# A change to a kernel

A Trainium2 kernel in raw Bass. Each change is traced through the code before it is run; then its result is given, and at the end why.

## The inputs

From the reference program:

~~~python
kernel_name = 'mk_sandwich_d1_jaxref_r8_a1e629'
~~~

The reference program's inputs, by name, type and shape:

~~~text
L0_attn_x: float32 [4, 256, 256]
L0_attn_Wq: float32 [256, 256]
L0_attn_Wk: float32 [256, 256]
L0_attn_Wv: float32 [256, 256]
L0_attn_Wo: float32 [256, 256]
L0_ffn_ln1_w: float32 [256]
L0_ffn_ln2_w: float32 [256]
L0_ffn_Wq: float32 [256, 4096]
L0_ffn_Wk: float32 [256, 512]
L0_ffn_Wv: float32 [256, 512]
L0_ffn_Wo: float32 [4096, 256]
L0_ffn_Wr: float32 [256, 32]
L0_ffn_expert_bias: float32 [32]
L0_ffn_Wg: float32 [32, 256, 128]
L0_ffn_Wu: float32 [32, 256, 128]
L0_ffn_Wd: float32 [32, 128, 256]
L0_ffn_Wsg: float32 [256, 128]
L0_ffn_Wsu: float32 [256, 128]
L0_ffn_Wsd: float32 [128, 256]
~~~

## The kernel

This version passes the check below. Parts that the changes do not touch are left out, as marked.

~~~python
from contextlib import ExitStack
import numpy as np
import concourse.bass as bass
from concourse import mybir
F32 = mybir.dt.float32
F32R = mybir.dt.float32r
BF16 = mybir.dt.bfloat16
ALU = mybir.AluOpType
ACT = mybir.ActivationFunctionType
AX = mybir.AxisListType.X
PART = 128
NB, SEQ, D = 4, 256, 256
NC = D // PART
NTT = SEQ // PART
NT = NB * NTT
# ... lines 16 to 18 left out
HPI, PAIRS = 8, 4
PCOLS = PART + SEQ
A_HEADS, A_DH = 16, 16
A_ITS = NB * A_HEADS // HPI
A_QKV = 3 * HPI * A_DH
STACK = 64
KV, DH = 4, 128
B_ITS = NB * KV
# ... lines 27 to 31 left out
NE, TOPK, FF = 32, 8, 128
EW = 2 * NC * FF + D
def wait(eng, sem, value):
    if isinstance(value, int) and value <= 0:
        return
    eng.wait_ge(sem, value)
def three(nc, out, w_hi, w_lo, m_hi, m_lo, start, stop, skip=False):
    nc.tensor.matmul(out, w_lo, m_hi, start=start, stop=False, skip_group_check=skip)
    nc.tensor.matmul(out, w_hi, m_lo, start=False, stop=False, skip_group_check=skip)
    return nc.tensor.matmul(out, w_hi, m_hi, start=False, stop=stop, skip_group_check=skip)
# ... lines 42 to 51 left out
    def sb(self, name, shape, dt=F32, ctx=None):
        return (ctx or self.ctx).enter_context(self.nc.sbuf_tensor(self.tag + name, shape, dt))
    def sem(self, name, ctx=None):
        return (ctx or self.ctx).enter_context(self.nc.semaphore(self.tag + name))
class Norm:
# ... lines 57 to 76 left out
    def moments(self, dve, b, tile, arrived=None):
        nc = self.m.nc
        lo, hi = NTT * b, NTT * (b + 1)
# ... lines 80 to 104 left out
    def factors(self, dve, b):
        nc = self.m.nc
        lo, hi = NTT * b, NTT * (b + 1)
        dve.wait_ge(self.root_ready, b + 1)
        at = self.link(nc.vector.reciprocal(self.factor[:, :, lo:hi], self.den[:, :, lo:hi]))
# ... lines 110 to 123 left out
class Turn:
    def __init__(self, m, ctx, name, src, dst, banks=(0, 1, 2, 3), weight=None):
        self.m, self.src, self.dst, self.weight, self.banks = m, src, dst, weight, banks
# ... lines 127 to 130 left out
    def bank(self, b):
        return self.m.banks[:, self.banks[b], :].rearrange("p (c t) -> p c t", c=NC)
    def slot(self, b, part, c):
        at = b * SLOT + part * NC * SEQ + c * SEQ
# ... lines 135 to 168 left out
def prepare(m, dram):
    nc = m.nc
    m.tag = "pre_"
    with ExitStack() as ctx:
# ... lines 173 to 175 left out
        sem = lambda name: m.sem(name, ctx=ctx)
# ... lines 177 to 186 left out
        def w_slot(i, part):
# ... lines 188 to 191 left out
            half = m.a_wqkv[:, at:at + 2 * NC * A_QKV]
            return half.rearrange("p (g c n) -> p c g n", g=2, c=NC)[:, :, :, i * PART:(i + 1) * PART]
        @block.sync
        def _(sp):
            x = dram["x"].rearrange("b (t p) d -> p (b t) d", p=PART)
            for t in range(NT):
                sp.dma_start(m.x[:, t, :], x[:, t, :]).then_inc(x_loaded[t], 16)
            sp.dma_start(m.rope[:], dram["rope"]).then_inc(rope_loaded, 16)
# ... lines 200 to 202 left out
            sp.dma_start(m.wr_raw[:], dram["wr"].rearrange("(c p) e -> p c e", p=PART)).then_inc(wr_loaded, 16)
            sp.dma_start(m.bias[:], dram["expert_bias"].rearrange("(o e) -> o e", o=1)
                         .to_broadcast([PART, NE])).then_inc(tables_loaded, 16)
            for dst, src in group_weights(m, dram, 0):
                sp.dma_start(dst, src).then_inc(tables_loaded, 16)
            sp.wait_ge(tables_loaded, 16 * (3 + W_DMAS))
# ... lines 209 to 250 left out
        def act_weights(act, i):
            act.wait_ge(w_turned, i + 1)
            dst, src = w_views(i, 0)
            nc.scalar.activation(dst, src, ACT.Copy, scale=w_scale[i]).then_inc(w_hi, 1)
# ... lines 255 to 259 left out
        def _(act):
            for i, name in enumerate(("a_wq", "a_wk", "a_wv", "a_wo")):
# ... lines 262 to 272 left out
            nc.scalar.activation(m.wr[:, 0, :, :], m.wr_raw[:], ACT.Copy).then_inc(wr_hi, 1)
            act.wait_ge(rope_turned, 1)
            nc.scalar.activation(m.rope_t[:], w_bank(0), ACT.Copy)
        def dve_weights(dve, i):
# ... lines 277 to 279 left out
            for c in range(NC):
                last = nc.vector.scalar_tensor_tensor(
                    out=dst[:, c], in0=src[:, c], scalar=w_scale[i], in1=hi[:, c].bitcast(F32),
                    op0=ALU.mult, op1=ALU.subtract)
# ... lines 284 to 297 left out
class Attention:
    DRAIN = 5
    ITS = UNITS = 0
# ... lines 301 to 306 left out
        sb, sem = self.sb, self.sem
# ... lines 308 to 335 left out
    def sb(self, name, shape, dt=F32):
        return self.m.sb(name, shape, dt, ctx=self.ctx)
    def sem(self, name):
        return self.m.sem(name, ctx=self.ctx)
    COPIED = 3
    def src(self, it, part, c, t):
        at = part * NC * SEQ + c * SEQ + t * PART
# ... lines 343 to 354 left out
    def pe_scores(self, pe, it, p, P):
        nc, m = self.m.nc, self.m
        wait(pe, self.qt_ready, P + 1)
# ... lines 358 to 370 stand in the diff
        wait(pe, self.pt_ready, P)
        for h in range(2):
# ... lines 373 to 376 left out
    def stage(self, it, p, lag):
        P = PAIRS * it + p - lag
        if isinstance(P, int) and not 0 <= P < PAIRS * self.ITS:
# ... lines 380 to 383 left out
    def late_unit(self, it, p, units):
        if p == 0:
            known = isinstance(it, int) and not 0 < it < self.ITS
            return None if known or len(self.schedule[-1]) < 2 else (it, self.schedule[-1][1])
        return (it + 1, self.schedule[p - 1][1]) if units and len(self.schedule[p - 1]) > 1 else None
    def slot_pe(self, pe, it, p, units=True):
# ... lines 390 to 400 left out
        if u is not None:
# ... lines 402 to 404 left out
        if not self.LATE_NEXT and u is not None and len(self.schedule[p]) > 1:
            self.pe_unit(pe, it + 1, self.schedule[p][1])
    def act_exp(self, act, p, P):
        nc, m = self.m.nc, self.m
        wait(act, self.pt_full, P - PAIRS + 1)
        for h in range(2):
            wait(act, self.max_ready, 2 * P + 1 + h)
            for t in range(NTT):
                lo, width = t * PART, (t + 1) * PART
                k = 2 * h + t
                last = nc.scalar.activation(self.prob[:, p, h, lo:lo + width],
                                            m.s_ps[:, h, lo:lo + width], ACT.Exp,
# ... lines 417 to 419 left out
    def act_prob_t(self, act, p, P):
        wait(act, self.pt_full, P + 1)
        wait(act, self.pv_done, P - 1)
        self.m.nc.scalar.activation(self.prob_t[:, p % 2, 0, :], self.m.pt_ps[:, 0:2 * PCOLS],
                                    ACT.Copy).then_inc(self.pt_hi, 1)
    def slot_act(self, act, it, p, units=True):
# ... lines 426 to 436 left out
        if u is not None:
# ... lines 438 to 442 left out
    def dve_max(self, dve, p, P):
        nc, m = self.m.nc, self.m
        wait(dve, self.exp_done, 2 * P - 2)
        for h in range(2):
            wait(dve, self.s_full, 2 * P + 1 + h)
            for t in range(NTT):
                lo, width = t * PART, (t + 1) * PART
                last = nc.vector.tensor_reduce(self.negmax[:, p % 2, t, h:h + 1],
                                               m.s_ps[:, h, lo:lo + width], AX, ALU.max, negate=True)
            last.then_inc(self.max_ready, 1)
    def dve_normalise(self, dve, p, P):
# ... lines 454 to 459 left out
        for h in range(2):
            for t in range(NTT):
                lo, width = t * PART, (t + 1) * PART
                k = 2 * h + t
                row = self.prob[:, p, h, lo:lo + width]
                last = nc.vector.tensor_scalar(row, row, self.rsum[:, p, k:k + 1], None, ALU.mult)
        last.then_inc(self.prob_ready, 1)
    def pool_normalise(self, pool, p, P):
        wait(pool, self.rsum_ready, P + 1)
        rsum = self.rsum[:, p, :].rearrange("p (h t) -> p h t", h=2)
        for t in range(NTT):
            lo, width = t * PART, (t + 1) * PART
            rows = self.prob[:, p, :, lo:lo + width]
# ... lines 473 to 485 left out
    def slot_dve(self, dve, it, p, units=True):
# ... lines 487 to 502 left out
        if u is not None:
# ... lines 504 to 508 left out
    def run(self, eng, slot, middles, after=None):
        for it in range(2):
            for p in range(PAIRS):
                slot(eng, it, p)
        for first, last in middles:
            self.splitting = last <= self.ITS - NB
            with eng.Fori(first // self.UNROLL, last // self.UNROLL) as step:
# ... lines 516 to 519 left out
        for it in range(middles[-1][1], self.ITS):
            for p in range(PAIRS):
                slot(eng, it, p, units=it < self.ITS - 1)
        for k in range(self.DRAIN):
            P = PAIRS * self.ITS + k
# ... lines 525 to 527 left out
class AttentionA(Attention):
    ITS, UNITS = A_ITS, 4
# ... lines 530 to 533 left out
    def __init__(self, m, ctx):
        super().__init__(m, ctx, "a_")
        sb, sem = self.sb, self.sem
        self.src_t = sb("src_t", [PART, SLOT], F32R)
        self.qt = sb("qt", [PART, 2, 2, 2 * SEQ], F32R)
# ... lines 539 to 551 left out
    def q_stack(self, it, t, at, n):
        width = HPI * PART
        return self.m.q_stack[:, bass.ds((it % 2) * (NTT * width) + (t * width + at), n)]
    def slot_pool(self, pool, it, p, units=True):
# ... lines 556 to 564 left out
        at = part * 2 * NC * A_QKV + c * A_QKV
        return self.m.a_wqkv[:, bass.ds(group * (NC * A_QKV) + at, A_QKV)]
    def pe_unit(self, pe, it, u):
        nc, m = self.m.nc, self.m
        n = self.UNITS * it + u
        if u < NTT:
            self.wait_src(pe, it)
            wait(pe, self.unit_free, self.bank_free(it, n))
            for c in range(NC):
                last = three(nc, self.unit_bank(it, u)[:, 0:A_QKV], self.src(it, 0, c, u), self.src(it, 1, c, u),
# ... lines 575 to 587 left out
    def pe_queries_t(self, pe, it, p, P):
# ... lines 589 to 591 left out
        par = it % 2 if isinstance(it, int) else (self.parity + (p == 0)) % 2
        for h in range(2):
            at = (2 * p + h) * PART - (STACK if h else 0)
            for t in range(NTT):
                last = nc.tensor.transpose(m.qt_ps[:, h * SEQ + t * PART:h * SEQ + (t + 1) * PART],
                                           self.q_stack(par, t, at, PART).bitcast(F32), m.ident[:])
        last.then_inc(self.qt_full, 1)
    def pe_wait_keys(self, pe, it, p):
        if p % 2 == 0:
            wait(pe, self.kt_ready, 2 * it + p // 2 + 1)
    def keys(self, it, p, n):
# ... lines 603 to 610 stand in the diff
        if p == 0:
            wait(pe, self.v_ready, it + 1)
            wait(pe, self.o_ready, it)
        par = p % 2
        for h in range(2):
            head = 2 * p + h
            for k in range(NTT):
                width = SEQ - k * PART
                at = h * SEQ if k == 0 else 2 * SEQ + h * PART
                last = three(nc, m.o_ps[:, k * PART:SEQ],
                             self.v[:, 0, k, head, :], self.v[:, 1, k, head, :],
                             self.prob_t[:, par, 0, at:at + width], self.prob_t[:, par, 1, at:at + width],
                             head == 0 and k == 0, head == HPI - 1 and k == NTT - 1)
        last.then_inc(self.pv_done, 1)
    def pe_project(self, pe, it, p, P):
# ... lines 626 to 630 left out
        at = (it % 2) * D
        for t in range(NTT):
            last = three(nc, m.y_ps[:, t * D:(t + 1) * D],
# ... lines 634 to 636 left out
    def act_outputs(self, act, it, p, P):
# ... lines 638 to 641 left out
        self.m.nc.scalar.activation(self.ot[:, 0, :], self.m.o_ps[:, 0:SEQ],
                                    ACT.Copy).then_inc(self.o_hi, 1)
# ... lines 644 to 657 left out
    def act_values(self, act, it):
# ... lines 659 to 661 left out
        for t in range(NTT):
            row = self.values(it, t).rearrange("p (h d) -> p h d", h=HPI)
            last = nc.scalar.activation(self.v_view(0, t), row, ACT.Copy)
# ... lines 665 to 673 left out
    def act_queries(self, act, it, p, P):
        wait(act, self.qt_full, P + 1)
        wait(act, self.s_full, 2 * P - 2)
        self.m.nc.scalar.activation(self.qt[:, p % 2, 0, :], self.m.qt_ps[:],
                                    ACT.Copy).then_inc(self.qt_ready, 1)
# ... lines 679 to 689 left out
    def act_unit(self, act, it, u):
# ... lines 691 to 693 left out
        if u < NTT:
# ... lines 695 to 697 left out
            for src, dst in ((q, qs[:, :, 0:2, :]), (k, ks[:, :, 0:3:2, :])):
                twice = src.unsqueeze(2).to_broadcast([PART, HPI, 2, A_DH])
                last = nc.scalar.activation(dst, twice, ACT.Copy)
            last.then_inc(self.stack_hi, 1)
        else:
            wait(act, self.s_full, 2 * PAIRS * (it - 1))
            nc.scalar.activation(self.keys(it, 2 * (u - NTT), 2 * SEQ), self.unit_bank(it, u)[:],
                                 ACT.Copy).then_inc(self.kt_ready, 1)
# ... lines 706 to 720 left out
    def build(self, dram):
        nc, m = self.m.nc, self.m
        middles = ((2, self.ITS - 2),)
        block = self.ctx.enter_context(nc.Block())
        @block.sync
        def _(sp):
            def load(it, b):
                if not isinstance(it, int):
                    sp.wait_ge(self.unit_full, self.UNITS * (it - 1) + NTT)
                sp.dma_start(self.src_t[:].bitcast(F32), self.m.act_t[:, bass.ds(b * SLOT, SLOT)].bitcast(F32),
                             ).then_inc(self.src_loaded, 16)
            load(self.COPIED, 1)
            with sp.Fori(2, NB) as b:
                load(2 * b, b)
                load(2 * b + 1, b)
            sp.wait_ge(self.src_loaded, 16 * (self.ITS - self.COPIED))
# ... lines 737 to 754 left out
        def _(act):
            def split_weights(q):
                at = slice(q * WQUART, (q + 1) * WQUART)
                nc.scalar.activation(m.b_w[:, at], m.b_w_raw[:, at], ACT.Copy).then_inc(self.w_raw_hi, 1)
# ... lines 759 to 794 left out
            (raw_out, wo[:, bass.ds(g * HPI, HPI), :])]
class AttentionB(Attention):
    ITS = B_ITS
# ... lines 798 to 804 stand in the diff
        super().__init__(m, ctx, "b_")
        sb, sem = self.sb, self.sem
        self.w, self.w_raw = m.b_w, m.b_w_raw
        self.qt = sb("qt", [PART, PAIRS, 2, 2 * SEQ], F32R)
        work = sb("work", [PART, 6, 2 * SEQ])
        self.raw, self.swp, self.cos_part = (work[:, 2 * i:2 * i + 2, :] for i in range(3))
# ... lines 811 to 821 left out
        self.q_full = sem("q_full")
        self.raw_ready = sem("raw_ready")
        self.swapped = [sem(f"swapped{i}") for i in range(2)]
        self.cos_ready = sem("cos_ready")
# ... lines 826 to 843 left out
        at = (it // NB % 2) * (2 * B_W) + part * B_W + offset
        return self.w[:, at:at + n]
    def src(self, it, part, c, lo, n):
        at = self.batch(it) * SLOT + part * NC * SEQ + c * SEQ + lo
        return self.m.act_t[:, at:at + n]
    def q_bank(self, P):
        return self.m.o_ps if P == 1 else self.m.pj_ps
    def pe_queries(self, pe, P):
        nc, it, p = self.m.nc, P // PAIRS, P % PAIRS
# ... lines 853 to 858 stand in the diff
                at = c * B_QKV + (2 * p + h) * DH
                last = three(nc, out, self.w_at(it, 0, at, DH), self.w_at(it, 1, at, DH),
                             self.src(it, 0, c, 0, SEQ), self.src(it, 1, c, 0, SEQ), c == 0, c == NC - 1)
# ... lines 862 to 868 stand in the diff
        wait(sp, self.raw_ready, P + 1)
        wait(sp, self.q_added, P - 1)
        half = DH // 2
        for to, of in ((0, half), (half, 0)):
            sp.dma_start(self.swp[to:to + half, P % 2, :], self.raw[of:of + half, P % 2, :],
                         ).then_inc(self.swapped[P % 2], 16)
    def pairs_of(self, x, P):
        return x[:, P % 2, :].rearrange("p (h q) -> p h q", h=2)
# ... lines 877 to 885 stand in the diff
        wait(pool, self.swapped[P % 2], self.SWAPPED * (P // 2 + 1))
        sin = self.pairs_of(self.swp, P)
        nc.gpsimd.tensor_tensor(sin, sin, self.q_table(1), ALU.mult).then_inc(self.sin_ready, 1)
        wait(pool, self.cos_ready, P + 1)
        wait(pool, self.sin_ready, P + 1)
        total = self.cos_part[:, P % 2, :]
        nc.gpsimd.tensor_tensor(total, total, self.swp[:, P % 2, :], ALU.add).then_inc(self.q_added, 1)
    def act_queries(self, act, P):
        wait(act, self.q_added, P + 1)
        wait(act, self.s_full, 2 * (P - PAIRS + 1))
        self.m.nc.scalar.activation(self.qt[:, P % PAIRS, 0, :], self.cos_part[:, P % 2, :],
                                    ACT.Copy).then_inc(self.qt_hi, 1)
    def dve_queries(self, dve, P):
        wait(dve, self.qt_hi, P + 1)
        self.m.nc.vector.tensor_tensor(self.qt[:, P % PAIRS, 1, :], self.cos_part[:, P % 2, :],
                                       self.qt[:, P % PAIRS, 0, :].bitcast(F32),
                                       ALU.subtract).then_inc(self.qt_ready, 1)
    def kv_bank(self, it, u):
        m = self.m
        return m.y_ps if it == 0 and u == self.KV1 else m.qt_ps
    def pe_kv(self, pe, it, u):
        nc = self.m.nc
        bank = self.kv_bank(it, u)
        if u == self.KT:
            wait(pe, self.rotated, NTT * it + NTT)
            wait(pe, self.k_raw_ready, NTT * it + NTT)
            for t in range(NTT):
                last = nc.tensor.transpose(bank[:, t * PART:(t + 1) * PART], self.k_row[:, t, :], self.m.ident[:])
            last.then_inc(self.kv_full, 1)
            return
        t = u
        wait(pe, self.w_ready, 4 * (it // NB) + 3)
        if u == self.KV0:
            wait(pe, self.kt_ready, it)
        elif it:
            wait(pe, self.k_raw_ready, NTT * it + 1)
        for c in range(NC):
            at = c * B_QKV + HPI * DH
            last = three(nc, bank[:, 0:2 * DH], self.src(it, 0, c, t * PART, PART),
                         self.src(it, 1, c, t * PART, PART), self.w_at(it, 0, at, 2 * DH),
                         self.w_at(it, 1, at, 2 * DH), c == 0, c == NC - 1)
        last.then_inc(self.kv_full, 1)
    def act_kv(self, act, it, u):
        nc = self.m.nc
        bank = self.kv_bank(it, u)
        wait(act, self.kv_full, 3 * it + u + 1)
        if u == self.KT:
            wait(act, self.s_full, 2 * PAIRS * (it - 1))
            nc.scalar.activation(self.keys(it, 0, SEQ), bank[:, 0:SEQ], ACT.Copy).then_inc(self.kt_hi, 1)
            return
        wait(act, self.v_ready, it - 1)
        nc.scalar.activation(self.values(it, u, 1), bank[:, DH:2 * DH], ACT.Copy).then_inc(self.v_raw, 1)
        wait(act, self.rotated, NTT * it + u - 1)
        nc.scalar.activation(self.k_raw[:, u, :], bank[:, 0:DH], ACT.Copy).then_inc(self.k_raw_ready, 1)
    def dve_kv(self, dve, it, u):
        nc = self.m.nc
        if u == self.KT:
            wait(dve, self.kt_hi, it + 1)
            nc.vector.tensor_tensor(self.keys(it, 1, SEQ), self.kv_bank(it, u)[:, 0:SEQ],
                                    self.keys(it, 0, SEQ).bitcast(F32),
                                    ALU.subtract).then_inc(self.kt_ready, 1)
            return
        wait(dve, self.k_raw_ready, NTT * it + u + 1)
        wait(dve, self.rotated, NTT * it + u - 1)
        nc.vector.tensor_tensor(self.k_cos[:, u, :], self.k_raw[:, u, :], self.m.rope[:, 2, u, :],
                                ALU.mult).then_inc(self.k_cos_ready, 1)
    def pool_kv(self, pool, it, u):
# ... lines 953 to 956 left out
        nc.gpsimd.tensor_tensor(halves(self.k_sin[:, u, :]), halves(self.k_raw[:, u, :])[:, ::-1, :],
                                halves(self.m.rope[:, 3, u, :]), ALU.mult).then_inc(self.k_sin_ready, 1)
# ... lines 959 to 963 left out
    def keys(self, it, part, n):
        at = (it % 2) * (2 * SEQ) + part * SEQ
        return self.kt[:, at:at + n]
    def values(self, it, t, n):
        at = (it % 2) * (NTT * DH) + t * DH
        return self.v_row[:, at:at + n * DH]
    def act_values(self, act, it):
        wait(act, self.v_raw, NTT * (it + 1))
        wait(act, self.pv_done, PAIRS * it)
        self.m.nc.scalar.activation(self.v[:, 0, :, :].rearrange("p t n -> p (t n)"),
                                    self.values(it, 0, NTT), ACT.Copy).then_inc(self.v_hi, 1)
# ... lines 975 to 981 left out
        if p == 0:
            wait(pe, self.kt_ready, it + 1)
# ... lines 984 to 990 stand in the diff
        if p == 0:
            wait(pe, self.v_ready, it + 1)
        wait(pe, self.o_ready, P)
        pt = lambda part: self.prob_t[:, p % 2, part, :]
        three(nc, m.o_ps[:], self.v[:, 0, 0, :], self.v[:, 1, 0, :],
# ... lines 996 to 998 left out
        last = three(nc, later, self.v[:, 0, 1, :], self.v[:, 1, 1, :], tail(0), tail(1), False, True)
        last.then_inc(self.pv_done, 1)
    def pe_project(self, pe, it, p, P):
# ... lines 1002 to 1006 left out
        for h in range(2):
            for t in range(NTT):
# ... lines 1009 to 1011 left out
                last = three(nc, m.y_ps[:, t * D:(t + 1) * D], o(0), o(1), self.w_at(it, 0, row, D),
                             self.w_at(it, 1, row, D), p == 0 and h == 0 and t == 0,
                             p == PAIRS - 1 and h == 1 and t == NTT - 1, skip=True)
        last.then_inc(self.w_done, 1)
    def act_outputs(self, act, it, p, P):
        wait(act, self.pv_done, P + 1)
        wait(act, self.w_done, P - 1)
        self.m.nc.scalar.activation(self.ot[:, p % 2, 0, :], self.m.o_ps[:],
                                    ACT.Copy).then_inc(self.o_hi, 1)
# ... lines 1021 to 1026 left out
        at = self.batch(it) * (NTT * D)
# ... lines 1028 to 1033 left out
    def quarter(self, it, part=None):
        q = (it % NB) * WQUART
        if part is None:
            return self.w_raw[:, q:q + WQUART]
        at = ((it // NB + 1) % 2) * (2 * B_W) + q + part * B_W
        return self.w[:, at:at + WQUART]
    def act_weights(self, act, it):
        wait(act, self.w_loaded, 16 * W_DMAS * (it // NB + 1))
        wait(act, self.w_done, PAIRS * (it - 2) + 1)
        self.m.nc.scalar.activation(self.quarter(it, 0), self.quarter(it), ACT.Copy).then_inc(self.w_hi, 1)
# ... lines 1044 to 1054 left out
    def slot_pe(self, pe, P):
        it, p = P // PAIRS, P % PAIRS
        if self.runs(P):
            self.pe_scores(pe, *self.at(P))
        if it + 1 < self.ITS and p in self.KV_AT:
            self.pe_kv(pe, it + 1, self.KV_AT[p])
        if self.runs(P - 5):
# ... lines 1062 to 1067 stand in the diff
            self.pe_prob_t(pe, (P - 2) % PAIRS, P - 2)
    def slot_act(self, act, P):
        it, p = P // PAIRS, P % PAIRS
# ... lines 1071 to 1074 left out
        if self.runs(P):
            self.act_exp(act, p, P)
        if it + 1 < self.ITS and p in self.KV_AT:
# ... lines 1078 to 1083 stand in the diff
            self.act_values(act, it)
        if p == PAIRS - 2 and self.more_weights(it):
            self.act_weights(act, it)
    def slot_dve(self, dve, P):
        it, p = P // PAIRS, P % PAIRS
# ... lines 1089 to 1094 left out
        if self.runs(P - 1):
            self.dve_normalise(dve, (P - 1) % PAIRS, P - 1)
        if it + 1 < self.ITS and p in self.KV_AT:
# ... lines 1098 to 1103 stand in the diff
            self.dve_values(dve, it)
        if p == 0 and it >= 2:
            self.dve_add(dve, it - 2)
    def slot_pool(self, pool, P):
        it, p = P // PAIRS, P % PAIRS
# ... lines 1109 to 1112 left out
        if it + 1 < self.ITS and p in self.ROPE_AT:
# ... lines 1114 to 1118 left out
        for P in range(self.STAGES + self.TAIL):
# ... lines 1120 to 1122 left out
    def build(self, dram):
# ... lines 1124 to 1126 left out
        def _(sp):
            def load_weights(g):
                wait(sp, self.w_ready, 4 * g)
                for dst, src in group_weights(m, dram, g):
                    sp.dma_start(dst, src).then_inc(self.w_loaded, 16)
            load_weights(1)
            for P in range(self.STAGES):
# ... lines 1134 to 1136 left out
                self.sp_swap(sp, P)
            sp.wait_ge(self.w_ready, 4 * KV)
            for dst, src in expert_weights(m.e_w_raw, dram, 0):
                sp.dma_start(dst, src).then_inc(self.e_loaded, 16)
        @block.gpsimd
        def _(pool):
# ... lines 1143 to 1145 left out
            self.pool_kv(pool, 0, self.KV0)
            self.pool_kv(pool, 0, self.KV1)
# ... lines 1148 to 1155 left out
        def _(pe):
# ... lines 1157 to 1159 left out
            self.pe_kv(pe, 0, self.KV0)
            turn.tensor(pe, 1)
            self.pe_kv(pe, 0, self.KV1)
# ... lines 1163 to 1166 left out
            self.pe_kv(pe, 0, self.KT)
            self.pe_queries(pe, 2)
            pe.wait_ge(turn.lo_done, NB)
            def turn_h2(b):
                pe.wait_ge(*{0: (self.exp_done, 2 * self.STAGES),
                             1: (self.exp_done, 2 * self.STAGES),
                             2: (self.kt_ready, self.ITS),
                             3: (self.raw_ready, self.STAGES)}[b])
# ... lines 1175 to 1183 left out
        def _(act):
            def work(s):
                if s == 3:
                    self.act_kv(act, 0, self.KV0)
                    self.act_kv(act, 0, self.KV1)
# ... lines 1189 to 1191 left out
                if s == 5:
                    self.act_raw(act, 1)
                    self.act_kv(act, 0, self.KT)
# ... lines 1195 to 1207 left out
            def expert_0(b):
                act.wait_ge(self.e_loaded, 16 * len(expert_weights(m.e_w_raw, dram, 0)))
                act.wait_ge(self.w_done, PAIRS * (self.ITS - NB))
                nc.scalar.activation(m.e_w[:, 0, :], m.e_w_raw, ACT.Copy).then_inc(self.e_hi, 1)
# ... lines 1212 to 1216 left out
        def _(dve):
            def work(s):
# ... lines 1219 to 1223 left out
                if s == 5:
                    self.dve_cos(dve, 1)
                    self.dve_kv(dve, 0, self.KT)
# ... lines 1227 to 1230 left out
            def arrived(t):
                dve.wait_ge(self.y_added, self.ITS - NB + t // NTT + 1)
# ... lines 1233 to 1239 left out
class Join:
# ... lines 1241 to 1280 left out
    def gpsimd(self, pool, b):
        m, norm = self.m, self.norm_f
        pool.wait_ge(norm.ready, b + 1)
        for t in range(NTT * b, NTT * (b + 1)):
            last = m.nc.gpsimd.tensor_scalar(self.acc[:, t, :], m.x[:, t, :],
                                             norm.factor[:, 0, t:t + 1], norm.shift[:, 0, t:t + 1],
                                             ALU.mult, ALU.add)
        last.then_inc(self.f_ready, 1)
def router_scores(m, b):
    act_b = m.act_t[:].rearrange("p (b n) -> p b n", b=NB)
    for t in range(NTT):
        out = m.banks[:, 3, (NTT * b + t) * NE:(NTT * b + t + 1) * NE]
        for c in range(NC):
            tokens = lambda part: act_b[:, b, part * NC * SEQ + c * SEQ + t * PART:][:, 0:PART]
            last = three(m.nc, out, tokens(0), tokens(1), m.wr[:, 0, c, :], m.wr[:, 1, c, :],
# ... lines 1296 to 1298 left out
def expert_weights(raw, dram, e):
    gu_view = raw[:, 0:UP].rearrange("p (j c i) -> p j c i", j=2, c=NC)
# ... lines 1301 to 1307 left out
    return [(gu_view[:, 0, :, :], src[0]), (gu_view[:, 1, :, :], src[1]), (raw[:, UP:EW], down)]
def experts(m, dram):
    nc = m.nc
    m.tag = "moe_"
    half = NT * PART // 2
    steps = 2 * (NE + 1)
    with ExitStack() as ctx:
        sb = lambda name, shape, dt=F32: m.sb(name, shape, dt, ctx=ctx)
        sem = lambda name: m.sem(name, ctx=ctx)
        score = sb("score", [PART, NT, NE])
        biased = sb("biased", [PART, NT, NE])
        best = sb("best", [PART, NT, TOPK])
        struck = sb("struck", [PART, NT, NE])
        gate = sb("gate", [PART, NT, NE])
        gsum = sb("gsum", [PART, NT])
        gate_t = sb("gate_t", [NE, NT * PART])
# ... lines 1324 to 1332 stand in the diff
        gates_ready = sem("gates_ready")
        gate_turned, gate_copied, gate_out = sem("gate_turned"), sem("gate_copied"), sem("gate_out")
        w_loaded = [sem(f"w_loaded{i}") for i in range(2)]
        share_loaded = [sem(f"share_loaded{i}") for i in range(2)]
# ... lines 1337 to 1345 stand in the diff
        down_done = sem("down_done")
        ended = sem("ended")
        ln_done = sem("ln_done")
# ... lines 1349 to 1351 left out
        gu = [[m.banks[:, 2 * i + j, :] for j in range(2)] for i in range(2)]
# ... lines 1353 to 1360 left out
        def _(sp):
            def load(e, par):
                wait(sp, dn_ready, e - 1)
# ... lines 1364 to 1370 stand in the diff
            load(1, 1)
            sp.wait_ge(gate_copied, 1)
            sp.dma_start(dram["gates"], gate_t[:]).then_inc(gate_out, 16)
            sp.wait_ge(gate_out, 16)
            load_share(1, 1)
            load(2, 0)
            with sp.Fori(0, NE // 2 - 1) as j:
# ... lines 1378 to 1380 left out
            load_share(NE, 0)
            sp.wait_ge(share_loaded[0], 16 * (NE // 2))
            for b in range(NB):
                if b < NB - 1:
                    sp.wait_ge(added, b + 1)
                else:
                    sp.wait_ge(last_added, 1)
                sp.dma_start(dram["out"].rearrange("b (t p) d -> b p t d", p=PART)[b],
                             m.rows[:, NTT * b:NTT * (b + 1), :]).then_inc(out_done, 16)
            sp.wait_ge(out_done, 16 * NB)
        def pe_up(pe, e, n, par, between=None):
# ... lines 1392 to 1406 stand in the diff
            wait(pe, hid_ready, H + 1)
            for t in range(NT // 2):
                last = three(nc, sums[:, n * (NT // 2) + t, :],
                             hid[n][:, 0, t * PART:(t + 1) * PART], hid[n][:, 1, t * PART:(t + 1) * PART],
                             w[par][:, 0, UP:EW], w[par][:, 1, UP:EW],
                             first and t % 2 == 0, end and t % 2 == 1, skip=True)
            last.then_inc(down_done, 1)
        @block.tensor
        def _(pe):
# ... lines 1416 to 1419 left out
            def turn_gates():
                pe.wait_ge(gates_ready, 1)
                for t in range(NT):
                    last = nc.tensor.transpose(
                        m.banks[0:NE, 4 + t // 4, (t % 4) * PART:(t % 4 + 1) * PART], gate[:, t, :],
# ... lines 1425 to 1431 left out
            with pe.Fori(0, NE // 2 - 1) as j:
# ... lines 1433 to 1436 left out
            for n in range(2):
                pe_up(pe, NE, n, 0)
                pe_down(pe, NE - 1, n, 1)
            for n in range(2):
# ... lines 1441 to 1469 stand in the diff
            act.sem_inc(dn_hi, 1)
            act.wait_ge(routed, 1)
            nc.scalar.activation(score[:].rearrange("p t e -> p (t e)"), gu[1][1][:, 0:NT * NE],
# ... lines 1473 to 1491 stand in the diff
                last.then_inc(ln_done, 1)
            pipeline(((1, lambda b: b < NB - 1 and output(b)), (0, lambda b: final.roots(act, b))))
        def pool_split_up(pool, e, par):
            wait(pool, up_hi, e + 1)
            nc.gpsimd.tensor_tensor(w[par][:, 1, 0:UP], w_raw[par][:, 0:UP],
                                    w[par][:, 0, 0:UP].bitcast(F32), ALU.subtract).then_inc(up_ready, 1)
        def pool_split_down(pool, e, par):
# ... lines 1499 to 1551 stand in the diff
                n[0] += 1
                instruction.then_inc(route, 1)
                return n[0]
            dve.wait_ge(sigmoid_done, 1)
            rows_bias = m.bias[:].unsqueeze(1).to_broadcast([PART, NT, NE])
# ... lines 1557 to 1566 left out
            at = link(nc.vector.tensor_tensor(gate[:], gate[:], score[:], ALU.mult))
# ... lines 1568 to 1571 left out
            dve.wait_ge(route, at)
            nc.vector.tensor_tensor(gate[:], gate[:], gsum[:].unsqueeze(2).to_broadcast([PART, NT, NE]),
                                    ALU.mult).then_inc(gates_ready, 1)
# ... lines 1575 to 1586 stand in the diff
                nc.vector.tensor_tensor(acc[:, rows, :], sums[:, rows, :], acc[:, rows, :],
                                        ALU.add).then_inc(ended, 1)
            def arrived(t):
# ... lines 1590 to 1593 left out
            for t in range(NTT * (NB - 1), NT):
                at = final.link(nc.vector.tensor_scalar(m.rows[:, t, :], acc[:, t, :],
                                                        final.factor[:, 0, t:t + 1],
                                                        final.shift[:, 0, t:t + 1], ALU.mult, ALU.add))
# ... lines 1598 to 1601 left out
def program(nc, dram):
    with ExitStack() as ctx:
        m = Machine(nc, ctx)
        m.banks = ctx.enter_context(nc.psum_tensor("banks", [PART, 8, 512], F32))
        m.s_ps = m.banks[:, 0:2, :]
# ... lines 1607 to 1609 left out
        m.ident16 = m.sb("ident16", [PART, PART], BF16)
        m.mask = m.sb("mask", [PART, PART], BF16)
# ... lines 1612 to 1618 left out
        m.wr_raw = m.sb("wr_raw", [PART, NC, NE])
        m.wr = m.sb("wr", [PART, 2, NC, NE], F32R)
        m.bias = m.sb("bias", [PART, NE])
# ... lines 1622 to 1652 left out
    both = np.concatenate([tables / np.sqrt(float(DH)), tables]).astype(np.float32)
    return np.ascontiguousarray(both.reshape(4, NTT, PART, DH).transpose(2, 0, 1, 3))
def kernel(**inputs):
# ... lines 1656 to 1665 left out
    dram["gates"] = nc.dram_tensor("gates", (NE, NT * PART), F32, kind="Internal").ap()
# ... lines 1667 to 1670 left out
~~~

## The check

Each version is built for the chip and then run in the instruction-level simulator with its race detector on. The run must end, and the outputs must be finite and agree with the reference within bounds. A version can fail by a data race, a semaphore race, a deadlock, NaN or inf, wrong values, a read of memory that it has not written, or a refusal by the build. The simulator fills memory that was never written with NaN and refuses most reads of bytes that still belong to an earlier tile.

## Change 1, to the kernel above

~~~diff
--- before.py
+++ after.py
@@ -358,13 +358,17 @@
         self.pe_wait_keys(pe, it, p)
         for h in range(2):
             wait(pe, self.exp_done, 2 * P - 1 + h)
+            nc.tensor.matmul(self.diagonals(h), m.ident16[:], self.mask_twice(), start=True, stop=False,
+                             skip_group_check=True)
             for t in range(NTT):
                 lo, width = t * PART, (t + 1) * PART
-                out = m.s_ps[:, h, lo:lo + width]
-                diagonal = m.s_ps[:, h, lo + width - PART:lo + width]
-                self.pe_score(out, it, p, h, t, width)
-                last = nc.tensor.matmul(diagonal, m.ident16[:], m.mask[:], start=False, stop=True)
+                last = self.pe_score(m.s_ps[:, h, lo:lo + width], it, p, h, t, width)
             last.then_inc(self.s_full, 1)
+    def diagonals(self, h):
+        bank = self.m.s_ps[:, h, 0:2 * SEQ].rearrange("p (t n) -> p t n", t=NTT)
+        return bank[:, :, 0:PART]
+    def mask_twice(self):
+        return self.m.mask[:].unsqueeze(1).to_broadcast([PART, NTT, PART])
     def pe_prob_t(self, pe, p, P):
         nc, m = self.m.nc, self.m
         wait(pe, self.prob_ready, P + 1)
@@ -603,8 +607,8 @@
         return self.kt[:, bass.ds((it % 2) * (PAIRS * SEQ) + p * SEQ, n)]
     def pe_score(self, out, it, p, h, t, width):
         at = h * SEQ + t * PART
-        self.m.nc.tensor.matmul(out, self.qt[:, p % 2, 0, at:at + PART], self.keys(it, p, width),
-                                start=True, stop=False)
+        return self.m.nc.tensor.matmul(out, self.qt[:, p % 2, 0, at:at + PART], self.keys(it, p, width),
+                                       start=False, stop=True, skip_group_check=True)
     def pe_values(self, pe, it, p, P):
         nc, m = self.m.nc, self.m
         wait(pe, self.pt_ready, P + 1)
@@ -798,7 +802,8 @@
     STAGES = PAIRS * B_ITS
     POOL_NORMALISES = True
     KV0, KV1, KT = range(3)
-    KV_AT = {0: KV0, 1: KV1, 3: KT}
+    KV_AT = {0: KV0, 1: KV1}
+    KT_AT = 3
     ROPE_AT = {1: KV0, 2: KV1}
     SWAPPED = 32
     def __init__(self, m, ctx):
@@ -853,6 +858,7 @@
         wait(pe, self.w_ready, 4 * (it // NB) + 3)
         if P >= 2:
             wait(pe, self.raw_ready, P)
+            wait(pe, self.cos_ready, P)
         for h in range(2):
             out = self.q_bank(P)[:, h * SEQ:(h + 1) * SEQ]
             for c in range(NC):
@@ -862,7 +868,6 @@
         last.then_inc(self.q_full, 1)
     def act_raw(self, act, P):
         wait(act, self.q_full, P + 1)
-        wait(act, self.cos_ready, P - 1)
         wait(act, self.swapped[P % 2], self.SWAPPED * (P // 2))
         self.m.nc.scalar.activation(self.raw[:, P % 2, :], self.q_bank(P)[:], ACT.Copy).then_inc(self.raw_ready, 1)
     def sp_swap(self, sp, P):
@@ -877,9 +882,10 @@
     def q_table(self, kind):
         return self.m.rope_t[:, kind, :].unsqueeze(1).to_broadcast([PART, 2, SEQ])
     def dve_cos(self, dve, P):
-        wait(dve, self.raw_ready, P + 1)
+        wait(dve, self.q_full, P + 1)
         wait(dve, self.qt_ready, P - 1)
-        self.m.nc.vector.tensor_tensor(self.pairs_of(self.cos_part, P), self.pairs_of(self.raw, P),
+        self.m.nc.vector.tensor_tensor(self.pairs_of(self.cos_part, P),
+                                       self.q_bank(P).rearrange("p (h q) -> p h q", h=2),
                                        self.q_table(0), ALU.mult).then_inc(self.cos_ready, 1)
     def pool_rotate(self, pool, P):
         nc = self.m.nc
@@ -984,7 +990,8 @@
     def pe_score(self, out, it, p, h, t, width):
         at = h * SEQ + t * PART
         q = lambda part: self.qt[:, p, part, at:at + PART]
-        three(self.m.nc, out, q(0), q(1), self.keys(it, 0, width), self.keys(it, 1, width), True, False)
+        return three(self.m.nc, out, q(0), q(1), self.keys(it, 0, width), self.keys(it, 1, width), False,
+                     True, skip=True)
     def pe_values(self, pe, it, p, P):
         nc, m = self.m.nc, self.m
         wait(pe, self.pt_ready, P + 1)
@@ -1062,6 +1069,8 @@
             self.pe_project(pe, *self.at(P - 5))
         if self.runs(P - 4):
             self.pe_values(pe, *self.at(P - 4))
+        if it + 1 < self.ITS and p == self.KT_AT:
+            self.pe_kv(pe, it + 1, self.KT)
         if self.runs(P + 3):
             self.pe_queries(pe, P + 3)
         if self.runs(P - 2):
@@ -1078,6 +1087,8 @@
             self.act_kv(act, it + 1, self.KV_AT[p])
         if self.runs(P - 4):
             self.act_outputs(act, *self.at(P - 4))
+        if it + 1 < self.ITS and p == self.KT_AT:
+            self.act_kv(act, it + 1, self.KT)
         if self.runs(P + 3):
             self.act_raw(act, P + 3)
         if self.runs(P) and p == PAIRS - 1:
@@ -1098,6 +1109,8 @@
             self.dve_kv(dve, it + 1, self.KV_AT[p])
         if self.runs(P - 4):
             self.dve_outputs(dve, *self.at(P - 4))
+        if it + 1 < self.ITS and p == self.KT_AT:
+            self.dve_kv(dve, it + 1, self.KT)
         if self.runs(P + 3):
             self.dve_cos(dve, P + 3)
         if self.runs(P) and p == PAIRS - 1:
@@ -1324,9 +1337,7 @@
         w_raw = [m.e_w_raw, sb("w_raw1", [PART, EW])[:]]
         w = [m.e_w, sb("w1", [PART, 2, EW], F32R)[:]]
         share = [sb(f"share{i}", [PART, NT * PART]) for i in range(2)]
-        silu = [sb(f"silu{i}", [PART, half]) for i in range(2)]
-        scaled = [sb(f"scaled{i}", [PART, half]) for i in range(2)]
-        hidden = [sb(f"hidden{i}", [PART, half]) for i in range(2)]
+        gated = [sb(f"gated{i}", [PART, half]) for i in range(2)]
         hid = [sb(f"hid{i}", [PART, 2, half], F32R) for i in range(2)]
         final = Norm(m, ctx, "ln_o")
         routed, sigmoid_done, route = sem("routed"), sem("sigmoid_done"), sem("route")
@@ -1337,9 +1348,9 @@
         ones_ready = sem("ones_ready")
         up_hi, up_ready = sem("up_hi"), sem("up_ready")
         dn_hi, dn_ready = sem("dn_hi"), sem("dn_ready")
-        gu_full = sem("gu_full")
+        g_full, u_full = sem("g_full"), sem("u_full")
         silu_done = sem("silu_done")
-        scaled_done = sem("scaled_done")
+        gated_done = sem("gated_done")
         hidden_done = sem("hidden_done")
         hid_hi = sem("hid_hi")
         hid_ready = sem("hid_ready")
@@ -1364,7 +1375,7 @@
                 for dst, src in expert_weights(w_raw[par], dram, e):
                     sp.dma_start(dst, src).then_inc(w_loaded[par], 16)
             def load_share(e, par):
-                wait(sp, scaled_done, 2 * (e - 1))
+                wait(sp, gated_done, 2 * (e - 1))
                 row = dram["gates"][bass.ds(e - 1, 1), :].to_broadcast([PART, NT * PART])
                 sp.dma_start(share[par][:], row).then_inc(share_loaded[par], 16)
             sp.sem_inc(w_loaded[0], 16 * 3)
@@ -1392,15 +1403,15 @@
             H = 2 * e + n
             if n == 0:
                 wait(pe, up_ready, e + 1)
-            wait(pe, hidden_done, H - 1)
-            for j in range(2):
+            wait(pe, hid_ready, H - 1)
+            for j, full in enumerate((g_full, u_full)):
                 for c in range(NC):
                     at = (j * NC + c) * FF
                     last = three(nc, gu[n][j], w[par][:, 0, at:at + FF], w[par][:, 1, at:at + FF],
                                  half_tokens(0, c, n), half_tokens(1, c, n), c == 0, c == NC - 1)
+                last.then_inc(full, 1)
                 if between and j == 0:
                     between()
-            last.then_inc(gu_full, 1)
         def pe_down(pe, e, n, par, first=False, end=False):
             H = 2 * e + n
             wait(pe, dn_ready, e + 1)
@@ -1441,29 +1452,27 @@
                 pe_down(pe, NE, n, 0, end=True)
         def act_split_up(act, e, par, k):
             wait(act, w_loaded[par], 16 * 3 * (k + 1))
-            wait(act, gu_full, 2 * (e - 1))
+            wait(act, u_full, 2 * (e - 1))
             nc.scalar.activation(w[par][:, 0, 0:UP], w_raw[par][:, 0:UP], ACT.Copy).then_inc(up_hi, 1)
         def act_split_down(act, e, par):
             wait(act, down_done, 2 * (e - 1) + 1)
             nc.scalar.activation(w[par][:, 0, UP:EW], w_raw[par][:, UP:EW], ACT.Copy).then_inc(dn_hi, 1)
         def act_silu(act, e, n):
-            H = 2 * e + n
-            wait(act, gu_full, H + 1)
-            wait(act, scaled_done, H - 1)
-            nc.scalar.activation(silu[n][:], gu[n][0], ACT.Silu).then_inc(silu_done, 1)
+            wait(act, g_full, 2 * e + n + 1)
+            nc.scalar.activation(gu[n][0], gu[n][0], ACT.Silu).then_inc(silu_done, 1)
         def act_hidden(act, e, n):
             H = 2 * e + n
             wait(act, hidden_done, H + 1)
             wait(act, down_done, H)
-            nc.scalar.activation(hid[n][:, 0, :], hidden[n][:], ACT.Copy).then_inc(hid_hi, 1)
+            nc.scalar.activation(hid[n][:, 0, :], gu[n][0], ACT.Copy).then_inc(hid_hi, 1)
         def act_expert(act, e, par, k):
             act_silu(act, e, 0)
-            act_hidden(act, e - 1, 1)
-            act_split_down(act, e, par)
             if k is not None:
                 act_split_up(act, e + 1, 1 - par, k)
+            act_split_down(act, e, par)
+            act_hidden(act, e, 0)
             act_silu(act, e, 1)
-            act_hidden(act, e, 0)
+            act_hidden(act, e, 1)
         @block.scalar
         def _(act):
             act.sem_inc(up_hi, 1)
@@ -1473,19 +1482,19 @@
                                  ACT.Sigmoid).then_inc(sigmoid_done, 1)
             act_split_up(act, 1, 1, 0)
             act_silu(act, 0, 0)
+            act_hidden(act, 0, 0)
             act.wait_ge(gate_turned, 1)
             for i in range(2):
                 last = nc.scalar.activation(gate_t[:, i * half:(i + 1) * half], m.banks[0:NE, 4 + i, :],
                                             ACT.Copy)
             last.then_inc(gate_copied, 1)
             act_silu(act, 0, 1)
-            act_hidden(act, 0, 0)
+            act_hidden(act, 0, 1)
             with act.Fori(0, NE // 2 - 1) as j:
                 for k in range(2):
                     act_expert(act, 2 * j + 1 + k, 1 - k, j + 1)
             act_expert(act, NE - 1, 1, NE // 2)
             act_expert(act, NE, 0, None)
-            act_hidden(act, NE, 1)
             def output(b):
                 for t in range(NTT * b, NTT * (b + 1)):
                     last = final.apply(act, m.rows[:, t, :], acc[:, t, :], t)
@@ -1499,53 +1508,51 @@
             wait(pool, dn_hi, e + 1)
             nc.gpsimd.tensor_tensor(w[par][:, 1, UP:EW], w_raw[par][:, UP:EW],
                                     w[par][:, 0, UP:EW].bitcast(F32), ALU.subtract).then_inc(dn_ready, 1)
-        def pool_scale(pool, e, n, par):
-            H = 2 * e + n
-            wait(pool, silu_done, H + 1)
-            wait(pool, hidden_done, H - 1)
-            nc.gpsimd.tensor_tensor(scaled[n][:], silu[n][:], share[par][:, n * half:(n + 1) * half],
-                                    ALU.mult).then_inc(scaled_done, 1)
-        def pool_expert(pool, e, par, k, more=True):
-            wait(pool, share_loaded[par], 16 * k)
-            pool_scale(pool, e, 0, par)
-            pool_split_down(pool, e, par)
+        def pool_expert(pool, e, par, more=True):
             if more:
                 pool_split_up(pool, e + 1, 1 - par)
-            pool_scale(pool, e, 1, par)
+            pool_split_down(pool, e, par)
         @block.gpsimd
         def _(pool):
             nc.gpsimd.memset(share[0][:], 1.0).then_inc(ones_ready, 1)
             pool.sem_inc(up_ready, 1)
             pool.sem_inc(dn_ready, 1)
-            pool.wait_ge(ones_ready, 1)
-            pool_scale(pool, 0, 0, 0)
             pool_split_up(pool, 1, 1)
-            pool_scale(pool, 0, 1, 0)
             with pool.Fori(0, NE // 2 - 1) as j:
                 for k in range(2):
-                    pool_expert(pool, 2 * j + 1 + k, 1 - k, j + 1)
-            pool_expert(pool, NE - 1, 1, NE // 2)
-            pool_expert(pool, NE, 0, NE // 2, more=False)
+                    pool_expert(pool, 2 * j + 1 + k, 1 - k)
+            pool_expert(pool, NE - 1, 1)
+            pool_expert(pool, NE, 0, more=False)
             for b in range(NB - 1):
                 pool.wait_ge(ln_done, b + 1)
                 rows = slice(NTT * b, NTT * (b + 1))
                 nc.gpsimd.tensor_tensor(m.rows[:, rows, :], m.rows[:, rows, :], m.x[:, rows, :],
                                         ALU.add).then_inc(added, 1)
+        def dve_gate(dve, e, n, par):
+            H = 2 * e + n
+            wait(dve, u_full, H + 1)
+            wait(dve, hidden_done, H - 1)
+            nc.vector.tensor_tensor(gated[n][:], gu[n][1], share[par][:, n * half:(n + 1) * half],
+                                    ALU.mult).then_inc(gated_done, 1)
         def dve_hidden(dve, e, n):
             H = 2 * e + n
-            wait(dve, scaled_done, H + 1)
-            wait(dve, hid_ready, H - 1)
-            nc.vector.tensor_tensor(hidden[n][:], gu[n][1], scaled[n][:], ALU.mult).then_inc(hidden_done, 1)
+            wait(dve, silu_done, H + 1)
+            wait(dve, gated_done, H + 1)
+            nc.vector.tensor_tensor(gu[n][0], gu[n][0], gated[n][:], ALU.mult).then_inc(hidden_done, 1)
         def dve_split(dve, e, n):
             H = 2 * e + n
             wait(dve, hid_hi, H + 1)
-            nc.vector.tensor_tensor(hid[n][:, 1, :], hidden[n][:], hid[n][:, 0, :].bitcast(F32),
+            nc.vector.tensor_tensor(hid[n][:, 1, :], gu[n][0], hid[n][:, 0, :].bitcast(F32),
                                     ALU.subtract).then_inc(hid_ready, 1)
-        def dve_expert(dve, e):
-            dve_hidden(dve, e, 0)
-            dve_split(dve, e - 1, 1)
-            dve_hidden(dve, e, 1)
-            dve_split(dve, e, 0)
+        def dve_expert(dve, e, par, k):
+            if k is None:
+                wait(dve, ones_ready, 1)
+            else:
+                wait(dve, share_loaded[par], 16 * k)
+            for n in range(2):
+                dve_gate(dve, e, n, par)
+                dve_hidden(dve, e, n)
+                dve_split(dve, e, n)
         def dve_route(dve):
             n = [0]
             def link(instruction):
@@ -1575,12 +1582,12 @@
         @block.vector
         def _(dve):
             dve_route(dve)
-            dve_hidden(dve, 0, 0)
-            dve_hidden(dve, 0, 1)
-            dve_split(dve, 0, 0)
-            with dve.Fori(1, NE + 1) as e:
-                dve_expert(dve, e)
-            dve_split(dve, NE, 1)
+            dve_expert(dve, 0, 0, None)
+            with dve.Fori(0, NE // 2 - 1) as j:
+                for k in range(2):
+                    dve_expert(dve, 2 * j + 1 + k, 1 - k, j + 1)
+            dve_expert(dve, NE - 1, 1, NE // 2)
+            dve_expert(dve, NE, 0, NE // 2)
             def total(b):
                 dve.wait_ge(down_done, steps if b < NB // 2 else steps + 1)
                 rows = slice(NTT * b, NTT * (b + 1))
~~~

### Trace

1. Hunks in order:
 - `pe_scores`: one mask matmul opens score bank h, and the scores follow with start=False. New helpers `diagonals`, `mask_twice`.
 - A and B `pe_score`: return the matmul, with start False and stop True.
 - `KV_AT`/`KT_AT`: KT moves behind `values`/`outputs` on PE, ACT and DVE (bank `qt_ps`).
 - `pe_queries`: adds a `cos_ready` wait. `act_raw` loses one. `dve_cos` reads `q_bank(P)` in PSUM after `q_full`.
 - Experts: `silu`/`scaled`/`hidden` become `gated`, with the rest kept in `gu[n][0]`. `gu_full` splits into `g_full`/`u_full`. Pool scaling moves to `dve_gate`, and the ACT, Pool and DVE orders change.

2. Do the mask columns match? Old diagonals were 0..127 (t=0) and 128+256-128=256..383 (t=1). The new view splits 512 columns into two runs of 256 and keeps 0..127 and 256..383. Same columns. The moving operand is bf16 [128,2,128], 256 columns into one bank, and `ident16` is bf16 too.

3. Does start=False leave stale sums? The Trainium skill's PSUM page says `first_mm` clears the bank's bits, and a later matmul overwrites where the bit is clear and adds where set. The mask sets bits on 0..127 and 256..383. Score t=0 adds on 0..127. Score t=1 covers 128..383: it overwrites 128..255 and adds on 256..383. In B, the first of `three` overwrites 128..255 and the other two add. Each sum is score plus mask once.

4. Can the mask matmul hit a bank still being read? It stands after `wait(pe, self.exp_done, 2 * P - 1 + h)`, which is exp (P-1,h) complete, and that exp followed its max. `last` is now the returned score matmul, so `s_full` still covers the whole bank.

5. KT move, P=3, it=0. PE: scores(3), values(-1) absent, KT(1), queries(6). ACT: KT before raw(6). DVE: KT before cos(6). At P=7: PE values(3), KT(2), queries(10); ACT outputs(3), KT(2), raw(10); DVE outputs(3), KT(2), cos(10). Orders agree. `rotated` comes from Pool slots 1 and 2, and scores of the next iteration come one slot later. No cycle; the last iteration is excluded by `it + 1 < self.ITS`.

6. Could the `cos_ready` wait lock PE? queries(P+3) needs cos(P+2), issued in DVE slot P-1. That cos needs `q_full` P+3, given in PE slot P-1, and `qt_ready` P+1, which scores(P) already needed earlier in PE slot P. Prelude: queries(2) needs cos(0) and cos(1), and cos(1) stands ahead of DVE's KT(0). It closes.

7. Who reuses the query banks? For `pj_ps`, queries(P) waits both `raw_ready` P and `cos_ready` P. For `o_ps`, used at P=1, queries(2) waits for count 2 of both before the loop's values(0). `turn_h2(3)` names only `raw_ready`, but scores(15) on PE already needed `qt_ready` 16, which follows cos(15). `raw` no longer has DVE as reader, so the dropped `act_raw` wait has nothing left to protect; `swapped` still covers the DMA reader.

8. `act_raw(P)` and `dve_cos(P)` now both read `q_bank(P)` after the same `q_full`, with no order between them. Both only read, so no value depends on order. The skill's PSUM page says that two engines on one bank and quadrant collide on hardware, reads against reads included. The check here is a simulator with a race detector; the skill does not say whether that detector counts two reads. This stays an open risk.

9. Expert operands: ACT writes fp32 to PSUM, which is legal. `dve_gate`, `dve_hidden` and `dve_split` each have one PSUM and one SBUF input. GpSimd no longer touches the gating and receives no PSUM operand.

10. `gu[n]` reuse: `pe_up` H waits `hid_ready` H-1, which is split(H-2), the last reader of `gu[n][0]`. Gate(H-2), reader of `gu[n][1]`, had to finish before hidden(H-2). In one H: silu by `g_full` H+1, hidden by `silu_done` and `gated_done` H+1, copy by `hidden_done`, split by `hid_hi`. Every step is chained. `gated[n]` waits `hidden_done` H-1.

11. `down_done`: `total` waits 66 for half 0 and 67 for half 1, while 33 experts give 66 completions. The constants imply one initial increment in omitted lines. So `act_hidden` H waits for down(H-2), the user of `hid[n]`, and `act_split_down(e)` for down(e-2,1).

12. Deadlock, e=0: ACT hidden(0,0) needs DVE gate and hidden after routing. PE's gate turn needs only `gates_ready`, then ACT copies, silu(0,1), hidden(0,1). Middle e=5: silu(5,0), split_up(6) needs `u_full` 10 and its load, split_down(5), hidden(5,0), silu(5,1), hidden(5,1). PE up(6,0) needs `hid_ready` 11 and `up_ready` 7, both behind earlier ACT work. Last e=32: no split_up, and `pe_down(NE, n)` follows split(32,n).

13. With Pool scaling gone, is `w_raw` still protected from load(e+1)? That load waits `dn_ready` e, from Pool split_down(e-1), behind `dn_hi` from ACT. ACT reached it after silu(e-1,0), whose `g_full` needed `up_ready` e, so split_up(e-1) had completed.

14. Shares: load_share(e) waits `gated_done` 2(e-1), both gates of e-2. DVE waits 16(j+1) for e=2j+1 on par 1 and e=2j+2 on par 0, and 16·16 for 31 and 32; counts match. Expert 0 waits `ones_ready`, and load_share(2) waits its two gates. No two increments of one share semaphore overlap.

15. Overall: arithmetic, bits, orders and counts hold. The riskiest new access is `dve_cos` on `q_bank(P)`: its overwrite is closed by `wait(pe, self.cos_ready, P)`, and only the read beside ACT's read is unsettled. Being read against read, it is less likely to be reported than a write would be. The forecast is a pass, with a bank conflict as the main alternative.

Verdict before the run: it passes the check (chance of passing: 70 in 100).

### Result

The version failed with a data race.

~~~text
PsumBankConflict: PSUM bank conflict (core 0): Activation READ(banks) and the earlier DVE READ(banks) both use PSUM bank 5, partitions 0-31, and nothing orders them: the earlier instruction is DVE instruction #389 and engine Activation is only synchronized with DVE instructions through #388.
Prior Instruction I-9886 : DVE TensorTensor wait:S[b_q_full]>=1 out=[dt.float32@b_work_set+2048:[[3072, 128], [1, 512]]] in=[dt.float32@banks_set+2560:[[4096, 128], [1, 512]], dt.float32@rope_t_set:[[512, 128], [0, 2], [1, 256]]] op=AluOpType.mult  update:S[b_cos_ready]++1
Current Instruction I-8272 : ACT Activation wait:S[b_q_full]>=1 out=[dt.float32@b_work_set:[[3072, 128], [1, 512]]] in=[dt.float32@banks_set+2560:[[4096, 128], [1, 512]], 0, 1, 0] func=ActivationFunctionType.Copy  update:S[b_raw_ready]++1
~~~

## Trying a fix

Step 8. With `b_q_full`>=1, P=0: ACT I-8272 is `act_raw`, DVE I-9886 (#389) `dve_cos`, both in bank 5. Order the DVE read after `raw_ready`. Likewise, unless left-out PE lines wait for `gate_copied`, `act_hidden(0,0)` before the gate copies lets `pe_down(0,0)` overwrite banks 4 and 5; restore that order.

~~~diff
--- before.py
+++ after.py
@@ -883,5 +883,5 @@
         return self.m.rope_t[:, kind, :].unsqueeze(1).to_broadcast([PART, 2, SEQ])
     def dve_cos(self, dve, P):
-        wait(dve, self.q_full, P + 1)
+        wait(dve, self.raw_ready, P + 1)
         wait(dve, self.qt_ready, P - 1)
         self.m.nc.vector.tensor_tensor(self.pairs_of(self.cos_part, P),
@@ -1483,5 +1483,4 @@
             act_split_up(act, 1, 1, 0)
             act_silu(act, 0, 0)
-            act_hidden(act, 0, 0)
             act.wait_ge(gate_turned, 1)
             for i in range(2):
@@ -1489,4 +1488,5 @@
                                             ACT.Copy)
             last.then_inc(gate_copied, 1)
+            act_hidden(act, 0, 0)
             act_silu(act, 0, 1)
             act_hidden(act, 0, 1)
~~~

Count P+1 of `raw_ready` proves the ACT read complete and, through `q_full`, the bank filled; the older kernel had this same wait, so no cycle is likely. `cos_ready` still guards reuse by PE. The gate turn needs no hidden result, so the moved call cannot block it. The main risk is a second fault in the reworked experts, which may not have been reached. Chance of passing: 77 in 100.

The patched version passed the check.

The run confirms that `wait(dve, self.raw_ready, P + 1)` cures the reported conflict; the patched version was not run on a chip. It gives up the overlap of the two reads. A `cos_ready` P+1 wait in `act_raw` would deadlock here, since `act_raw(2)` stands ahead of `act_queries(0)`, which `dve_queries(0)`, ahead of `dve_cos(2)`, waits for; it was not run. That `pe_down(0,0)` could "overwrite banks 4 and 5" is a guess at left-out PE lines: no run showed it or tested the moved `act_hidden` alone, so that order may be unneeded.

## Why change 1 failed

The deciding rule comes from the message and from the Trainium skill's PSUM page: two engines on one bank and quadrant conflict even when both read, if nothing orders them. Before the change, `dve_cos` read `self.raw` in SBUF, so the pair shared no bank.

A chip would be exposed to harm if the reads overlap. The page reports `PSUM_COLLISION`, status 1004 and mostly wrong data for colliding readers. This kernel was not run on a chip.

The trace in hindsight. Step 8 found the exact pair but left it as "an open risk", with "Both only read, so no value depends on order." That sentence is false by the same PSUM page the step cites: colliding reads mostly return wrong data. Step 8 also treated the detector's handling of two reads as unknown, and step 15 discounted the conflict because it was "read against read". Its summary that "orders and counts hold" is false for the orders, since this pair had none. The cited page gives reads no exemption, so the missing order should have decided the verdict.

Step 7 closed bank reuse correctly against the next PE write, but that wait does not separate the two readers of the same fill. Its figures for the last stage are wrong: `STAGES = PAIRS * B_ITS` is 4 times 16, or 64, so the last scores are scores(63), which need `qt_ready` 64 and so follow cos(63), not scores(15), 16 and cos(15). The argument holds with the right numbers, and the patched version keeps that part of the change.

To carry over. When a change moves an engine's read from an SBUF copy to the PSUM source, look for another engine reading that bank and quadrant, and require that waits order the two, directly or through another engine, even if neither writes. A wait that guards the next PE write does not order the readers of one fill.
